# Merging the three DRAM key scratch tensors of the gated cross-attention kernel into one shared by both layers

A Trainium2 kernel in raw Bass, reviewed for correctness before it was run.

## The reference

~~~python
import numpy as np
import jax
import jax.numpy as jnp
def _softmax(x, axis=-1):
    return jax.nn.softmax(x, axis=axis)
def _gelu(x):
    return jax.nn.gelu(x, approximate=True)
def _silu(x):
    return jax.nn.silu(x)
def _sigmoid(x):
    return jax.nn.sigmoid(x)
def _layernorm(x, axis=-1, eps=1e-05):
    m = jnp.mean(x, axis=axis, keepdims=True)
    v = jnp.var(x, axis=axis, keepdims=True)
    return (x - m) / jnp.sqrt(v + eps)
def _scatter_add(tgt, idx, src, axis=0):
    return tgt.at[idx].add(src)
def _segment_sum(src, seg, n):
    return jax.ops.segment_sum(src, seg, n)
kernel_name = 'mk_flamingo_gated_d2_seqx_r8_9cfdcd'
def setup_inputs(seed: int=0):
    np.random.seed(seed)
    _w = jnp.asarray
    def _rec_inputs():
        import jax
        import jax.numpy as jnp
        _rk = jax.random.key(seed)
        x = 7.22e-05 + 1 * jax.random.normal(jax.random.fold_in(_rk, 1), (16, 128, 256), jnp.float32)
        _lenS = 128 - jax.random.randint(jax.random.fold_in(_rk, 7), (16,), 0, max(1, 128 // 4) + 1, jnp.int32)
        _lenS2 = 128 - jax.random.randint(jax.random.fold_in(_rk, 8), (16,), 0, max(1, 128 // 4) + 1, jnp.int32)
        _ctx_512P = jax.random.normal(jax.random.fold_in(_rk, 11), (16, 16, 64), jnp.float32)
        _ctx_512c = jax.random.dirichlet(jax.random.fold_in(_rk, 511), 0.3 * jnp.ones((16,), jnp.float32), (16, 128))
        _ctx_512t = jnp.einsum('bsk,bkd->bsd', _ctx_512c, _ctx_512P)
        _ctx_512t = _ctx_512t * jax.lax.rsqrt(jnp.mean(jnp.square(_ctx_512t)) + 1e-12) * 0.953939
        ctx_512 = -0.000514642 + 1.00011 * (_ctx_512t + 0.3 * jax.random.normal(jax.random.fold_in(_rk, 611), (16, 128, 64), jnp.float32))
        _g = jax.random.normal(jax.random.fold_in(_rk, 9001), (2, 2), jnp.float32)
        _g = jnp.sign(_g) * jnp.maximum(jnp.abs(_g), 1.0) + (_g == 0) * 1.0
        g_xattn = _g[0]
        g_ffn = _g[1]
        return (x, ctx_512, g_xattn, g_ffn)
    x, ctx_512, g_xattn, g_ffn = _rec_inputs()
    def _L0_xattn_setup():
        import jax, jax.numpy as jnp
        import numpy as np
        import math
        D_MODEL = 256
        N_HEADS = 16
        N_GROUPS = 4
        HEADS_PER_GROUP = N_HEADS // N_GROUPS
        HEAD_DIM = D_MODEL // N_HEADS
        B, S = (2, 256)
        key = jax.random.key(seed)
        k1, k2, k3, k4, k5 = jax.random.split(key, 5)
        q = jax.random.normal(k1, (B, S, D_MODEL), dtype=jnp.float32)
        k = jax.random.normal(k2, (B, S, N_GROUPS * HEAD_DIM), dtype=jnp.float32)
        v = jax.random.normal(k3, (B, S, N_GROUPS * HEAD_DIM), dtype=jnp.float32)
        lim = 1.0 / math.sqrt(D_MODEL)
        Wc = jax.random.uniform(k4, (D_MODEL, D_MODEL), minval=-lim, maxval=lim, dtype=jnp.float32)
        bc = jax.random.uniform(k5, (D_MODEL,), minval=-lim, maxval=lim, dtype=jnp.float32)
        return {'q': q, 'k': k, 'v': v, 'Wc': Wc, 'bc': bc}
    _L0_xattn_all = _L0_xattn_setup()
    _L0_xattn_in = {k: v for k, v in _L0_xattn_all.items() if k in ('Wc', 'bc')}
    del _L0_xattn_all
    def _L0_ffn_setup():
        import jax, jax.numpy as jnp
        import numpy as np
        def _sparsify_2to4(h):
            B, S, I = h.shape
            g = h.reshape(B, S, I // 4, 4)
            a = jnp.abs(g)
            _, idx = jax.lax.top_k(a, 2)
            pos = jnp.arange(4)
            mask = (pos == idx[..., 0:1]) | (pos == idx[..., 1:2])
            return (g * mask.astype(g.dtype)).reshape(B, S, I)
        key = jax.random.key(seed)
        k1, k2, k3, k4 = jax.random.split(key, 4)
        B, S, H, I = (4, 256, 256, 1024)
        x = jax.random.normal(k1, (B, S, H), dtype=jnp.float32)
        w_gate = jax.random.normal(k2, (H, I), dtype=jnp.float32) / np.sqrt(H)
        w_up = jax.random.normal(k3, (H, I), dtype=jnp.float32) / np.sqrt(H)
        w_down = jax.random.normal(k4, (I, H), dtype=jnp.float32) / np.sqrt(I)
        return {'x': x, 'w_gate': w_gate, 'w_up': w_up, 'w_down': w_down}
    _L0_ffn_all = _L0_ffn_setup()
    _L0_ffn_in = {k: v for k, v in _L0_ffn_all.items() if k in ('w_gate', 'w_up', 'w_down')}
    del _L0_ffn_all
    def _L1_xattn_setup():
        import jax, jax.numpy as jnp
        import numpy as np
        import math
        NUM_Q_HEADS = 32
        NUM_KV_HEADS = 8
        key = jax.random.key(seed)
        k1, k2, k3 = jax.random.split(key, 3)
        B, S, E = (2, 256, 256)
        kv_E = NUM_KV_HEADS * (E // NUM_Q_HEADS)
        q = jax.random.normal(k1, (B, S, E), dtype=jnp.float32)
        k = jax.random.normal(k2, (B, S, kv_E), dtype=jnp.float32)
        v = jax.random.normal(k3, (B, S, kv_E), dtype=jnp.float32)
        return {'q': q, 'k': k, 'v': v}
    _L1_xattn_all = _L1_xattn_setup()
    _L1_xattn_in = {k: v for k, v in _L1_xattn_all.items() if k in ()}
    del _L1_xattn_all
    def _L1_ffn_setup():
        import jax, jax.numpy as jnp
        import numpy as np
        B, S, DIM = (2, 256, 256)
        INTER = 176
        E = 8
        K = 2
        SHARED = 1
        ROUTE_SCALE = 1.0
        def _expert(xt, w1, w2, w3, cw=None):
            h = jax.nn.silu((xt @ w1.T).astype(jnp.float32)) * (xt @ w3.T).astype(jnp.float32)
            if cw is not None:
                h = cw[:, None] * h
            return h.astype(xt.dtype) @ w2.T
        key = jax.random.key(seed)
        ks = jax.random.split(key, 9)
        bf = lambda k, shape: (jax.random.normal(k, shape, dtype=jnp.float32) * 0.02).astype(jnp.bfloat16)
        return {'x': jax.random.normal(ks[0], (B, S, DIM), dtype=jnp.float32).astype(jnp.bfloat16), 'gate_w': jax.random.normal(ks[1], (E, DIM), dtype=jnp.float32) * 0.02, 'gate_b': jax.random.normal(ks[2], (E,), dtype=jnp.float32) * 0.01, 'w1': bf(ks[3], (E, INTER, DIM)), 'w2': bf(ks[4], (E, DIM, INTER)), 'w3': bf(ks[5], (E, INTER, DIM)), 'sw1': bf(ks[6], (SHARED * INTER, DIM)), 'sw2': bf(ks[7], (DIM, SHARED * INTER)), 'sw3': bf(ks[8], (SHARED * INTER, DIM))}
    _L1_ffn_all = _L1_ffn_setup()
    _L1_ffn_in = {k: v for k, v in _L1_ffn_all.items() if k in ('gate_w', 'gate_b', 'w1', 'w2', 'w3', 'sw1', 'sw2', 'sw3')}
    del _L1_ffn_all
    return {'x': x, 'ctx_512': ctx_512, 'g_xattn': g_xattn, 'g_ffn': g_ffn, 'L0_xattn_Wc': _L0_xattn_in['Wc'], 'L0_xattn_bc': _L0_xattn_in['bc'], 'L0_ffn_w_gate': _L0_ffn_in['w_gate'], 'L0_ffn_w_up': _L0_ffn_in['w_up'], 'L0_ffn_w_down': _L0_ffn_in['w_down'], 'L1_ffn_gate_w': _L1_ffn_in['gate_w'], 'L1_ffn_gate_b': _L1_ffn_in['gate_b'], 'L1_ffn_w1': _L1_ffn_in['w1'], 'L1_ffn_w2': _L1_ffn_in['w2'], 'L1_ffn_w3': _L1_ffn_in['w3'], 'L1_ffn_sw1': _L1_ffn_in['sw1'], 'L1_ffn_sw2': _L1_ffn_in['sw2'], 'L1_ffn_sw3': _L1_ffn_in['sw3']}
def reference(x, ctx_512, g_xattn, g_ffn, L0_xattn_Wc, L0_xattn_bc, L0_ffn_w_gate, L0_ffn_w_up, L0_ffn_w_down, L1_ffn_gate_w, L1_ffn_gate_b, L1_ffn_w1, L1_ffn_w2, L1_ffn_w3, L1_ffn_sw1, L1_ffn_sw2, L1_ffn_sw3):
    import jax
    import jax.numpy as jnp
    def _L0_xattn_ref(q, k, v, Wc, bc):
        import jax, jax.numpy as jnp
        import numpy as np
        import math
        D_MODEL = 256
        N_HEADS = 16
        N_GROUPS = 4
        HEADS_PER_GROUP = N_HEADS // N_GROUPS
        HEAD_DIM = D_MODEL // N_HEADS
        B, S = (2, 256)
        b, s, _ = q.shape
        qh = q.reshape(b, s, N_GROUPS, HEADS_PER_GROUP, HEAD_DIM).transpose(0, 2, 3, 1, 4)
        kh = k.reshape(b, s, N_GROUPS, HEAD_DIM).transpose(0, 2, 1, 3)
        vh = v.reshape(b, s, N_GROUPS, HEAD_DIM).transpose(0, 2, 1, 3)
        scale = 1.0 / math.sqrt(HEAD_DIM)
        scores = jnp.einsum('bghsd,bgtd->bghst', qh, kh) * scale
        probs = jax.nn.softmax(scores, axis=-1)
        out = jnp.einsum('bghst,bgtd->bghsd', probs, vh)
        out = out.transpose(0, 3, 1, 2, 4).reshape(b, s, D_MODEL)
        return out @ Wc.T + bc
    def _L0_ffn_ref(x, w_gate, w_up, w_down):
        import jax, jax.numpy as jnp
        import numpy as np
        def _sparsify_2to4(h):
            B, S, I = h.shape
            g = h.reshape(B, S, I // 4, 4)
            a = jnp.abs(g)
            _, idx = jax.lax.top_k(a, 2)
            pos = jnp.arange(4)
            mask = (pos == idx[..., 0:1]) | (pos == idx[..., 1:2])
            return (g * mask.astype(g.dtype)).reshape(B, S, I)
        h = jax.nn.silu(jnp.einsum('bsh,hi->bsi', x, w_gate)) * jnp.einsum('bsh,hi->bsi', x, w_up)
        h_sparse = _sparsify_2to4(h)
        return jnp.einsum('bsi,ih->bsh', h_sparse, w_down)
    def _L1_xattn_ref(q, k, v):
        import jax, jax.numpy as jnp
        import numpy as np
        import math
        NUM_Q_HEADS = 32
        NUM_KV_HEADS = 8
        B, S, E = q.shape
        H, KV = (NUM_Q_HEADS, NUM_KV_HEADS)
        D = E // H
        G = H // KV
        scale = math.sqrt(D)
        qh = q.reshape(B, S, KV, G, D).transpose(0, 2, 3, 1, 4)
        kh = k.reshape(B, S, KV, D).transpose(0, 2, 1, 3)
        vh = v.reshape(B, S, KV, D).transpose(0, 2, 1, 3)
        scores = jnp.einsum('bkgsd,bktd->bkgst', qh, kh) / scale
        weights = jax.nn.softmax(scores, axis=-1)
        out = jnp.einsum('bkgst,bktd->bkgsd', weights, vh)
        return out.transpose(0, 3, 1, 2, 4).reshape(B, S, E)
    def _L1_ffn_ref(x, gate_w, gate_b, w1, w2, w3, sw1, sw2, sw3):
        import jax, jax.numpy as jnp
        import numpy as np
        B, S, DIM = (2, 256, 256)
        INTER = 176
        E = 8
        K = 2
        SHARED = 1
        ROUTE_SCALE = 1.0
        def _expert(xt, w1, w2, w3, cw=None):
            h = jax.nn.silu((xt @ w1.T).astype(jnp.float32)) * (xt @ w3.T).astype(jnp.float32)
            if cw is not None:
                h = cw[:, None] * h
            return h.astype(xt.dtype) @ w2.T
        Bx, Sx, D = x.shape
        xt = x.reshape(-1, D)
        T = xt.shape[0]
        scores = xt.astype(jnp.float32) @ gate_w.T
        scores = jnp.sqrt(jax.nn.softplus(scores))
        biased = scores + gate_b
        _, idx = jax.lax.top_k(biased, K)
        weights = jnp.take_along_axis(scores, idx, axis=1) * ROUTE_SCALE
        cw = jnp.einsum('tk,tke->te', weights, jax.nn.one_hot(idx, E, dtype=jnp.float32))
        y = jnp.zeros((T, D), dtype=xt.dtype)
        for e in range(E):
            y = y + _expert(xt, w1[e], w2[e], w3[e], cw[:, e])
        z = _expert(xt, sw1, sw2, sw3)
        return (y + z).reshape(Bx, Sx, D)
    x = x + jnp.tanh(g_xattn[0]) * _L0_xattn_ref(_layernorm(x, axis=-1), ctx_512, ctx_512, L0_xattn_Wc, L0_xattn_bc)
    x = x + jnp.tanh(g_ffn[0]) * _L0_ffn_ref(_layernorm(x, axis=-1), L0_ffn_w_gate, L0_ffn_w_up, L0_ffn_w_down)
    x = x + jnp.tanh(g_xattn[1]) * _L1_xattn_ref(_layernorm(x, axis=-1), ctx_512, ctx_512)
    x = x + jnp.tanh(g_ffn[1]) * _L1_ffn_ref(_layernorm(x, axis=-1), L1_ffn_gate_w, L1_ffn_gate_b, L1_ffn_w1, L1_ffn_w2, L1_ffn_w3, L1_ffn_sw1, L1_ffn_sw2, L1_ffn_sw3)
    return x
_drawn_inputs = setup_inputs
def setup_inputs(seed=0):
    import zlib
    import numpy as np
    out = dict(_drawn_inputs(seed))
    spreads = {'g_ffn': (-1.0, 0.6)}
    factors = {'L1_ffn_gate_w': 4.297,
     'L1_ffn_gate_b': 8.0,
     'L1_ffn_w1': 3.741,
     'L1_ffn_w2': 3.654,
     'L1_ffn_w3': 3.664,
     'L1_ffn_sw1': 5.124,
     'L1_ffn_sw2': 5.081,
     'L1_ffn_sw3': 5.065}
    for name, (base, spread) in spreads.items():
        noise = np.random.default_rng([zlib.crc32(name.encode()), seed]).standard_normal(out[name].shape)
        drawn = base * np.exp(spread * noise) if base else spread * noise
        out[name] = jnp.asarray(drawn.astype(out[name].dtype))
    for name, factor in factors.items():
        out[name] = (out[name] * factor).astype(out[name].dtype)
    return out
~~~

## The kernel before

This version passed the check below.

Parts that the change does not touch are left out, as marked.

~~~python
from contextlib import ExitStack
import numpy as np
import concourse.bass as bass
from concourse import mybir
ALU = mybir.AluOpType
ACT = mybir.ActivationFunctionType
F32 = mybir.dt.float32
F32R = mybir.dt.float32r
BF16 = mybir.dt.bfloat16
AX = mybir.AxisListType
def flamingo_block(nc, x, ctx_kv, ctx_t, g_x, g_f, wc_t, bc, w_up, w_down, gate_w_t, gate_b, w13, w2, out):
    B, T, D = x.shape
    C = ctx_kv.shape[2]
    P = 128
    assert T == P and D == 2 * P and C == 64
    KT = D // P
    G0, HD0 = 4, 16
    G1, HD1 = 8, 8
    HPG = 4
    BLK = 32
    ROW = BLK // 2
    I0 = w_down.shape[0]
    E = gate_b.shape[0]
    EI = 176
    I1 = (E + 1) * EI
    NT1 = -(-I1 // P)
    PAIR = 2 * EI
    EPS = 1e-5
    LEAD = 4
    NX = 6
    assert I0 == 8 * P and E == 8
    ctx = ExitStack()
    with ctx:
        def sb(name, shape, dt=F32):
            return ctx.enter_context(nc.sbuf_tensor(name, shape, dt))
        def sem(name):
            return ctx.enter_context(nc.semaphore(name))
# ... lines 38 to 47 left out
        gate_raw = sb("gate_raw", [P, KT, E])
        gb = sb("gb", [P, E])
        bcg = sb("bcg", [P, D])
        graw = sb("graw", [P, 4])
        tg = sb("tg", [P, 4])
        ident = sb("ident", [P, P])
        neg_half = sb("neg_half", [P, 1])
        half = sb("half", [P, E])
        tie = sb("tie", [P, 2, E, E], BF16)
        xr = [sb(f"xr_{s}", [P, D]) for s in range(NX)]
        v1 = [sb(f"v1_{b}", [P, G1, BLK]) for b in range(2)]
        cl = [sb(f"cl_{b}", [P, C]) for b in range(2)]
        x0 = [sb(f"x0_{b}", [P, D]) for b in range(2)]
        y = sb("y", [P, D])
        ct = [sb(f"ct_{b}", [P, C]) for b in range(2)]
        v0 = [sb(f"v0_{b}", [P, G0, BLK]) for b in range(2)]
        k0a = [sb(f"k0a_{s}", [P, G0, T], F32R) for s in range(2)]
        k0b = [sb(f"k0b_{s}", [P, G0, T], F32R) for s in range(2)]
        k1 = [sb(f"k1_{s}", [P, G1, T], F32R) for s in range(2)]
        a_stat = sb("a_stat", [P, 6])
        a_mv = sb("a_mv", [P, 2])
        a_ve = sb("a_ve", [P, 1])
        a_rs = sb("a_rs", [P, 1])
        a_xn = sb("a_xn", [P, D])
        q0a = sb("q0a", [P, HPG, G0, BLK])
        q0b = sb("q0b", [P, HPG, G0, BLK])
        q1 = sb("q1", [P, HPG, G1, BLK])
        mx = sb("mx", [P, 2, 4, HPG])
        mt = sb("mt", [2 * 4 * HPG, P], F32R)
        qt = [sb(f"qt{b}", [P, 2, HPG * T], F32R) for b in range(2)]
        pt = sb("pt", [P, G1, HPG * T])
        ot = sb("ot", [P, 2, HPG * T])
        rec = sb("rec", [P, HPG, G1])
        on = sb("on", [P, D])
        ao_hi = sb("ao_hi", [P, KT, P], F32R)
        ao_lo = sb("ao_lo", [P, KT, P], F32R)
        f_stat = sb("f_stat", [P, 6])
        f_mv = sb("f_mv", [P, 2])
        f_ve = sb("f_ve", [P, 1])
        f_rs = sb("f_rs", [P, 1])
        f_xn = sb("f_xn", [P, D])
        at_hi = [sb(f"at_hi{b}", [P, KT, P], F32R) for b in range(2)]
        at_lo = [sb(f"at_lo{b}", [P, KT, P], F32R) for b in range(2)]
        HW = NT1 * P
        work = sb("work", [P, 2 * HW + 2 * I0])
        hid = [work[:, HW * b:HW * (b + 1)] for b in range(2)]
        sg = [work[:, 2 * HW + I0 * b:2 * HW + I0 * (b + 1)] for b in range(2)]
        ht_hi = sb("ht_hi", [P, NT1, P], F32R)
        ht_lo = sb("ht_lo", [P, NT1, P], F32R)
        CH = 512
        NG = CH // 4
        pmax = sb("pmax", [P, 2, NG])
        pmin = sb("pmin", [P, 2, NG])
        lose = sb("lose", [P, 2, 2, NG], BF16)
        both = sb("both", [P, 2, NG], BF16)
        lead = sb("lead", [P, 2, NG], BF16)
        keep = sb("keep", [P, 2, CH], BF16)
        rt = sb("rt", [P, 10, E])
        cmp = sb("cmp", [P, 2, E, E], BF16)
        rank = sb("rank", [P, E])
        cw = [sb(f"cw{b}", [P, E]) for b in range(2)]
        half_bank = [[ctx.enter_context(nc.psum_tensor(f"bank{h}{b}", [P, 512], F32)) for b in range(2)]
                     for h in range(4)]
        QK, PV, UP, DOWN = half_bank
        kd0a = nc.dram_tensor("kd0a", (G0, 2, HD0, B * T), F32, kind="Internal").ap()
        kd0b = nc.dram_tensor("kd0b", (G0, HD0, B * T), F32, kind="Internal").ap()
        kd1 = nc.dram_tensor("kd1", (G1, 3, HD1, B * T), F32, kind="Internal").ap()
        names = """
        ld_kt ld_small ld_up ld_down ld_wc ld_w13 ld_w2 scratch_k0 scratch_k1
        c_mem c_sel c_oh c_tg c_hi c_kh c_kl c_lo c_vec c_late c_k1
        xb_done v0_done v1_done
        a_stats a_mvd a_veps a_rstd a_norm a_q_hi a_q_hi2 a_q_lo a_qt_ps a_qt_ps2 a_qt a_qt2
        a_m a_r a_mt_ps a_mt a_s a_e
        a_pv a_ot a_otT a_rec a_on a_onT a_aohi a_aolo a_proj a_out
        f_stats f_mvd f_veps f_rstd f_norm f_xt_ps f_at_hi f_at_lo
        f_g0 f_u0 f_g1 f_u1 f_sg0 f_sg1 f_h0 f_h1
        f_gx1 f_ux1 f_sgx1 f_hx1 f_gx2 f_ux2 f_sgx2 f_hx2 f_gx3 f_ux3 f_sgx3 f_hx3
        f_abs0 f_abs1 f_pairs0 f_pairs1 f_first0 f_first1 f_second0 f_second1 f_cmp0 f_cmp1 f_lead0 f_lead1 f_cmp2 f_cmp3 f_rank f_keep0 f_keep1 f_hm0 f_hm1
        f_sh f_lg f_sgs f_hs f_r2 f_r3 f_r4 f_r5 f_r6 f_r7 f_r8 f_r9 f_r11 f_cw
        f_t0 f_t1 f_t2 f_t3 f_th0 f_th1 f_th2 f_th3 f_tl0 f_tl1 f_tl2 f_tl3 f_y f_out
        """.split()
        S = {n: sem(n) for n in names}
        ld_x = [sem(f"ld_x{b}") for b in range(2)]
        ld_ct = [sem(f"ld_ct{b}") for b in range(2)]
        ld_m = [sem(f"ld_m{b}") for b in range(2)]
        ld_cl = [sem(f"ld_cl{b}") for b in range(2)]
        ld_k0 = [sem(f"ld_k0{s}") for s in range(2)]
        ld_k1 = [sem(f"ld_k1{s}") for s in range(2)]
        st_y = sem("st_y")
        def wait(eng, name, n):
            eng.wait_ge(S[name], n + 1)
        def wait_before(eng, name, n, back=1):
            if n >= back:
                eng.wait_ge(S[name], n + 1 - back)
        def wait_part(eng, name, n, k):
            eng.wait_ge(S[name], 8 * n + k)
        SLOT = 20000
        TIMES = {
            "Pool": {
                (0, 0): [-12726, -11933, -8176, 2795, 4595],
                (0, 1): [-14992, -14516, -10388, -1699],
                (1, 0): [19249],
                (1, 1): [20461],
                (2, 0): [36844, 36845, 48715, 48716, 53506],
                (2, 1): [36843, 36844, 39683, 39684, 39685, 40505, 41937, 41938, 41939],
                (3, 0): [57067, 57628, 58227],
                (3, 1): [58491],
                "one_hot_1": [-11725],
                "late_constants": [24996],
                "load_w13": [45000],
                "load_w2": [80360],
            },
            "Act": {
                (0, 0): [521, 2075, 5158],
                (0, 1): [867, 868, 4047, 4048],
                (1, 0): [17463, 19059, 21601, 22294, 25145, 27473, 34511, 36218],
                (1, 1): [18686, 18758, 22595, 23037, 27030, 29353, 30610, 31365, 31366, 31430, 34845, 35181],
                (2, 0): [48564, 54697, 56775, 59277, 61858],
                (2, 1): [49748, 54795, 55454, 56580, 58664, 59330],
                (3, 0): [60865, 74180, 75237],
                (3, 1): [59488, 61027, 74290, 75390, 75654, 75655, 78503],
                "prepare": [2709],
                "round_keys": [5972],
                "round_up": [38364],
                "round_down": [56819],
            },
            "PE": {
                (0, 0): [-559, 1533, 1773, 3821, 8011],
                (0, 1): [-1272, -1125, 1621, 1727, 3080, 4372, 5878, 7533, 9827, 10033],
                (1, 0): [12633, 16179, 17889, 19242, 20545, 22954, 25084, 28315, 30810, 30811],
                (1, 1): [11343, 17832, 18192, 19630, 21061, 22142, 22909, 23562, 24493, 26674, 27223, 29747],
                (2, 0): [40913, 43206, 43207, 44676, 46174, 50799, 51022, 52507, 52737, 53443],
                (2, 1): [41823, 44672, 44836, 44837, 52109, 52264, 56478, 56479],
                (3, 0): [62720, 62721, 67431, 67482, 69795, 69922, 70871],
                (3, 1): [56809, 57045, 57046, 57752, 58221, 58222, 58601, 58894, 60897, 62455, 68659, 68660, 69301, 69659, 71223, 71285, 72899, 74382, 74526, 76358, 76405, 76406],
            },
            "DVE": {
                (0, 0): [-8224, -7540, -4574, 3719, 3982, 5012, 8198],
                (0, 1): [-7873, -7778, -5383, 3095, 3886, 4635, 5254, 7725, 8138, 9437, 9689],
                (1, 0): [25738, 27325, 28964, 31426],
                (1, 1): [29304, 29487, 30476],
                (2, 0): [40158, 40701, 42725, 43673, 50585, 52980, 52981, 54646, 55617, 56053],
                (2, 1): [40607, 40972, 42519, 43997, 54331, 54366, 57026, 57561, 58994, 59696],
                (3, 0): [58299, 62408, 62442, 62736, 64117, 64749, 68087, 71940],
                (3, 1): [58839, 59684, 61673, 66074, 69280, 71861, 72107, 73343, 76365],
                "prepare": [-3234],
                "split_keys": [17241],
                "split_up": [41480],
                "split_down": [60289],
            },
        }
        units = [(0, i) for i in range(LEAD)]
        for i in range(B - LEAD):
            units += [(1, i), (0, LEAD + i)]
        units += [(1, i) for i in range(B - LEAD, B)]
        at = {u: n for n, u in enumerate(units)}
        def merge(name, halves, once=()):
            steps = []
            for n, (L, i) in enumerate(units):
                for h, half in enumerate(halves):
                    run = half(i, L)
                    next(run)
                    steps += [(SLOT * n + t, n, h, run) for t in TIMES[name][h, L]]
            steps += [(TIMES[name][part.__name__][0], -1, 0, part()) for part in once]
            for *_, run in sorted(steps, key=lambda s: s[:3]):
                next(run, None)
        def use(i):
            return i // 2 + 1
        kt_raw = pt[0:C, 4:8, :].rearrange("p g t -> p (g t)")
        kh, kl = (t[0:C, :, :].rearrange("p k n -> p (k n)") for t in (down_hi, down_lo))
        HEAD = 2 * T
        wc_raw = ot[:, 0, :].rearrange("p (k n) -> p k n", k=KT)
        up_raw = [work[:, 2 * I0 * k:2 * I0 * (k + 1)] for k in range(KT)]
        down_raw = pt[:, 4:8, :].rearrange("p g (k n) -> p (g k) n", n=D)
        block = ctx.enter_context(nc.Block())
        G = [G0, G1]
        HD = [HD0, HD1]
        @block.sync
        def _(sp):
            def load_x(i, s):
                sp.dma_start(x0[s][:, :], x[i]).then_inc(ld_x[s], 16)
            def load_ct(i, s):
                sp.dma_start(ct[s][:, :], ctx_kv[i]).then_inc(ld_ct[s], 16)
            def load_cl(i, s):
                sp.dma_start(cl[s][:, :], ctx_kv[i]).then_inc(ld_cl[s], 16)
            def first_k0(i, s, hi, lo):
                cols = slice(T * i, T * (i + 1))
                for g in range(G0):
                    rows = slice(HD0 * g, HD0 * (g + 1))
                    for r in (BLK * g, BLK * g + HD0):
                        sp.dma_start(k0a[s][r:r + HD0, g, :].bitcast(F32), hi[rows, cols]).then_inc(ld_k0[s], 16)
                    if lo is not None:
                        sp.dma_start(k0b[s][BLK * g:BLK * g + HD0, g, :].bitcast(F32), lo[rows, cols])\
                            .then_inc(ld_k0[s], 16)
            def load_k0(i, s):
                for g in range(G0):
                    sp.dma_start(k0a[s][BLK * g:BLK * (g + 1), g, :].bitcast(F32),
                                 kd0a[g].rearrange("a d (b t) -> (a d) b t", t=T)[:, i, :]).then_inc(ld_k0[s], 16)
                    sp.dma_start(k0b[s][BLK * g:BLK * g + HD0, g, :].bitcast(F32),
                                 kd0b[g].rearrange("d (b t) -> d b t", t=T)[:, i, :]).then_inc(ld_k0[s], 16)
            def load_k1(i, s):
                for g in range(G1):
                    r = BLK * (g % 4)
                    sp.dma_start(k1[s][r:r + 3 * HD1, g, :].bitcast(F32),
                                 kd1[g].rearrange("a d (b t) -> (a d) b t", t=T)[:, i, :]).then_inc(ld_k1[s], 16)
            sp.dma_start(kt_raw[:, 0:HEAD], ctx_t[:, 0:HEAD]).then_inc(S["ld_kt"], 16)
            load_x(0, 0)
            sp.dma_start(graw[:, 0:2], g_x.partition_broadcast(P)).then_inc(S["ld_small"], 16)
            sp.dma_start(graw[:, 2:4], g_f.partition_broadcast(P)).then_inc(S["ld_small"], 16)
            sp.dma_start(bcg[:, :], bc.partition_broadcast(P)).then_inc(S["ld_small"], 16)
            sp.dma_start(gb[:, :], gate_b.partition_broadcast(P)).then_inc(S["ld_small"], 16)
            sp.dma_start(gate_raw[:, :, :], gate_w_t.rearrange("(k p) e -> p k e", p=P)).then_inc(S["ld_small"], 16)
            sp.wait_ge(S["c_mem"], 9)
            sp.wait_ge(S["c_kh"], 1)
            first_k0(0, 0, kh.bitcast(F32), None)
            load_x(1, 1)
            load_ct(0, 0)
            load_ct(1, 1)
            for k in range(KT):
                sp.dma_start(up_raw[k], w_up[k * P:(k + 1) * P, :]).then_inc(S["ld_up"], 16)
            sp.wait_ge(S["c_kl"], 1)
            sp.wait_ge(S["c_oh"], 2)
            first_k0(1, 1, kh.bitcast(F32), kl.bitcast(F32))
            def stage_k0(cols):
                for a in range(2):
                    sp.dma_start(kd0a[:, a, :, cols], kh[:, cols].bitcast(F32)).then_inc(S["scratch_k0"], 16)
                sp.dma_start(kd0b.rearrange("g d n -> (g d) n")[:, cols], kl[:, cols].bitcast(F32))\
                  .then_inc(S["scratch_k0"], 16)
            def stage_keys():
                sp.wait_ge(S["c_kh"], 2)
                sp.wait_ge(S["c_kl"], 2)
                stage_k0(slice(HEAD, 2 * HEAD))
                sp.wait_ge(S["scratch_k0"], 16 * 3)
            def stage_rest():
                stage_k0(slice(2 * HEAD, B * T))
                sp.dma_start(down_raw, w_down.rearrange("(k p) n -> p k n", p=P)).then_inc(S["ld_down"], 16)
                for a, part in enumerate((kh, kh, kl)):
                    sp.dma_start(kd1[:, a], part.bitcast(F32)).then_inc(S["scratch_k1"], 16)
            def first_keys_1():
                for s in range(2):
                    load_cl(s, s)
                sp.wait_ge(S["c_k1"], 2)
                sp.wait_ge(S["scratch_k1"], 16 * 3)
                for s in range(2):
                    load_k1(s, s)
            def norm_read(L, i):
                if i + 2 < B and L == 0:
                    wait(sp, "a_norm", at[L, i])
                    wait(sp, "xb_done", i)
                    wait(sp, "v0_done", i)
                    load_x(i + 2, i % 2)
                    load_ct(i + 2, i % 2)
                elif i + 2 < B:
                    wait(sp, "v1_done", i)
                    load_cl(i + 2, i % 2)
            def keys_read(L, i):
                if i + 2 < B:
                    wait_part(sp, "a_s", at[L, i], 8)
                    if L == 0:
                        if i == 2:
                            sp.wait_ge(S["scratch_k0"], 16 * 6)
                        load_k0(i + 2, i % 2)
                    else:
                        load_k1(i + 2, i % 2)
            def maxima(L, i):
                if L == 1:
                    wait(sp, "a_mt", at[L, i])
                    b = at[L, i] % 2
                    for t in range(2):
                        rows = slice(HPG * 4 * t, HPG * 4 * (t + 1))
                        sp.dma_start(qt[b][3 * HD1:P:BLK, t, :].bitcast(F32), mt[rows, :].bitcast(F32))\
                            .then_inc(ld_m[i % 2], 16)
            def result(L, i):
                if L == 1:
                    wait(sp, "f_out", at[L, i])
                    sp.dma_start(out[i], y[:, :]).then_inc(st_y, 16)
            for t in range(len(units) + 3):
                for h, step in ((0, norm_read), (1, keys_read), (0, maxima), (3, result)):
                    if 0 <= t - h < len(units):
                        step(*units[t - h])
                if t == 0:
                    stage_keys()
                if t == 1:
                    stage_rest()
                if t == 2:
                    first_keys_1()
            sp.wait_ge(st_y, 16 * B)
        @block.gpsimd
        def _(pool):
            pool.memset(ident[:, :], 0.0).then_inc(S["c_mem"], 1)
            pool.memset(pt[:, 0, :], 0.0).then_inc(S["c_mem"], 1)
            pool.memset(q0a[:, :, :, :], 0.0).then_inc(S["c_mem"], 1)
            pool.memset(neg_half[:, :], -0.5).then_inc(S["c_mem"], 1)
            pool.wait_ge(S["c_mem"], 2)
            pool.affine_select(out=ident[:, :], in_=ident[:, :], compare_op=ALU.not_equal, fill=1.0,
                               base=0, pattern=[[-1, P]], channel_multiplier=1).then_inc(S["c_sel"], 1)
            def one_hot_rows(half_, row):
                v = pt[:, half_, :].rearrange("p (g t) -> p g t", g=4)
                return pool.affine_select(out=v, in_=v, compare_op=ALU.not_equal, fill=1.0, base=-row,
                                          pattern=[[-BLK, 4], [0, T]], channel_multiplier=1)
            one_hot_rows(0, HD0).then_inc(S["c_sel"], 1)
            for t in k0a:
                pool.memset(t[:, :, :].bitcast(F32), 0.0).then_inc(S["c_mem"], 1)
            pool.memset(q0b[:, :, :, :], 0.0).then_inc(S["c_mem"], 1)
            for t in v0:
                pool.memset(t[:, :, :], 0.0).then_inc(S["c_mem"], 1)
            pool.wait_ge(S["c_mem"], 9)
            for t in v0:
                pool.memset(t[:, :, HD0:HD0 + 1], 1.0).then_inc(S["c_sel"], 1)
            def one_hot_1():
                pool.memset(pt[:, 2, :], 0.0).then_inc(S["c_mem"], 1)
                pool.wait_ge(S["c_mem"], 10)
                one_hot_rows(2, 3 * HD1).then_inc(S["c_sel"], 1)
                yield
            def late_constants():
# ... lines 363 to 369 left out
                for t in v1:
                    for r in range(2):
                        pool.memset(t[:, 4 * r:4 * r + 4, ROW * r + HD1:ROW * r + HD1 + 1], 1.0)\
                            .then_inc(S["c_late"], 1)
                pool.affine_select(out=tie[:, 0], in_=tie[:, 0], compare_op=ALU.is_ge, fill=1.0,
# ... lines 375 to 385 left out
            def attention_1(i, L):
# ... lines 387 to 396 left out
                if L == 0:
# ... lines 398 to 407 left out
                    pool.wait_ge(ld_ct[c], 16 * use(i))
                    pool.tensor_copy(v0[c][:, :, 0:HD0], ct[c][:, :].rearrange("p (g d) -> p g d", g=G0))\
                        .then_inc(S["v0_done"], 1)
                else:
                    if i >= 2:
                        wait(pool, "a_pv", at[1, i - 2])
                    pool.wait_ge(ld_cl[c], 16 * use(i))
                    cv = cl[c][:, :].rearrange("p (g d) -> p g d", g=G1)
                    for r in range(2):
                        last = pool.tensor_copy(v1[c][:, 4 * r:4 * r + 4, ROW * r:ROW * r + HD1],
                                                cv[:, 4 * r:4 * r + 4, :])
                    last.then_inc(S["v1_done"], 1)
# ... lines 420 to 450 left out
                    pool.tensor_scalar(rt[:, 4, :], rt[:, 2, :], -1.0, None, ALU.add).then_inc(S["f_r5"], 1)
                    yield
                    wait(pool, "f_r5", i)
                    pool.tensor_tensor(rt[:, 5, :], rt[:, 1, :], rt[:, 4, :], ALU.subtract).then_inc(S["f_r6"], 1)
                    yield
                    wait(pool, "f_r6", i)
                    pool.tensor_tensor(rt[:, 6, :], rt[:, 5, :], rt[:, 7, :], ALU.add).then_inc(S["f_r9"], 1)
                    yield
                    wait(pool, "f_r4", i)
                    wait(pool, "f_r9", i)
                    pool.tensor_tensor(rt[:, 6, :], rt[:, 6, :], rt[:, 3, :], ALU.add).then_inc(S["f_r7"], 1)
                    yield
                    wait(pool, "f_r7", i)
                    pool.tensor_tensor(rt[:, 8, :], rt[:, 6, :], half[:, :], ALU.pow).then_inc(S["f_r8"], 1)
                    yield
                    wait(pool, "f_r8", i)
                    pool.tensor_tensor(rt[:, 9, :], rt[:, 8, :], gb[:, :], ALU.add).then_inc(S["f_r11"], 1)
            def ffn_2(i, L):
                yield
                n, b, c = at[L, i], at[L, i] % 2, i % 2
                if L == 0:
                    yield from losers_and_leads(1, i)
                    yield
                    drop(1, i, b)
            def load_w13():
                pool.wait_ge(S["ld_up"], 16 * KT)
                pool.dma_start(w13_r[:, :, 0:2 * I1], w13.rearrange("(k p) n -> p k n", p=P)).then_inc(S["ld_w13"], 16)
                yield
            def load_w2():
                full = (NT1 - 1) * P
                pool.wait_ge(S["c_late"], 2)
                pool.dma_start(w2_r[:, 0:NT1 - 1, :], w2[0:full].rearrange("(k p) n -> p k n", p=P))\
                    .then_inc(S["ld_w2"], 16)
                pool.dma_start(w2_r[0:I1 - full, NT1 - 1, :], w2[full:I1]).then_inc(S["ld_w2"], 16)
                yield
            merge("Pool", (attention_1, attention_2, ffn_1, ffn_2), (one_hot_1, late_constants, load_w13, load_w2))
        @block.scalar
        def _(act):
            act.dma_start(wc_raw, wc_t.rearrange("(k p) n -> p k n", p=P)).then_inc(S["ld_wc"], 16)
            act.wait_ge(S["ld_kt"], 16)
            act.activation(kh[:, 0:HEAD], kt_raw[:, 0:HEAD], ACT.Copy).then_inc(S["c_kh"], 1)
            act.dma_start(kt_raw[:, HEAD:], ctx_t[:, HEAD:]).then_inc(S["ld_kt"], 16)
            act.wait_ge(S["c_kl"], 1)
            act.wait_ge(S["c_oh"], 1)
            for g in range(G0):
                act.dma_start(k0b[0][BLK * g:BLK * g + HD0, g, :].bitcast(F32),
                              kl[HD0 * g:HD0 * (g + 1), 0:T].bitcast(F32)).then_inc(ld_k0[0], 16)
            def prepare():
                act.wait_ge(S["ld_small"], 16 * 5)
                act.activation(tg[:, :], graw[:, :], ACT.Tanh).then_inc(S["c_tg"], 1)
                act.activation(gate_hi, gate_raw[:, :, :], ACT.Copy).then_inc(S["c_hi"], 1)
                act.wait_ge(S["ld_wc"], 16)
                act.activation(wc_hi[:, :, :], wc_raw, ACT.Copy).then_inc(S["c_hi"], 1)
                yield
            def round_keys():
                act.wait_ge(S["ld_kt"], 16 * 2)
                act.activation(kh[:, HEAD:], kt_raw[:, HEAD:], ACT.Copy).then_inc(S["c_kh"], 1)
                yield
            def round_up():
                act.wait_ge(S["ld_up"], 16 * KT)
                for k in range(KT):
                    act.activation(up_hi[:, k, :], up_raw[k], ACT.Copy).then_inc(S["c_hi"], 1)
                yield
            def round_down():
                act.wait_ge(S["scratch_k1"], 16 * 3)
                for s in range(2):
                    act.wait_ge(ld_k0[s], 16 * 3 * G0)
                act.wait_ge(S["ld_down"], 16)
                act.activation(down_hi[:, :, :], down_raw, ACT.Copy).then_inc(S["c_hi"], 1)
                yield
            def attention_1(i, L):
                yield
                n, b, c = at[L, i], at[L, i] % 2, i % 2
                d = HD[L]
                wait(act, "a_norm", n)
                xv = a_xn[:, :].rearrange("p (g j d) -> p j g d", g=G[L], j=HPG)
                if i:
                    wait(act, "a_mt_ps" if L == 0 else "a_qt_ps2", at[0, i - 1] if L == 0 else i - 1)
                if L == 0:
                    act.activation(q0a[:, :, :, 0:d].bitcast(F32R), xv, ACT.Copy).then_inc(S["a_q_hi"], 1)
                    yield
                    act.activation(q0b[:, :, :, 0:d].bitcast(F32R), xv, ACT.Copy).then_inc(S["a_q_hi2"], 1)
                else:
                    if i == 0:
                        act.wait_ge(S["c_late"], 12)
                    act.activation(q1[:, :, :, 0:d].bitcast(F32R), xv, ACT.Copy).then_inc(S["a_q_hi"], 1)
                    yield
                    act.activation(q1[:, :, :, 2 * d:3 * d].bitcast(F32R), xv, ACT.Copy).then_inc(S["a_q_hi2"], 1)
                yield
                wait(act, "a_qt_ps", n)
                act.activation(qt[b][:, 0, :], QK[0][:, :], ACT.Copy).then_inc(S["a_qt"], 1)
                if L == 1:
                    yield
                    wait(act, "a_qt_ps2", i)
                    act.activation(qt[b][:, 1, :], QK[1][:, :], ACT.Copy).then_inc(S["a_qt2"], 1)
            def attention_2(i, L):
                yield
                n, b, c = at[L, i], at[L, i] % 2, i % 2
                yield
                wait(act, "a_mt_ps", n)
                if L == 0:
                    act.activation(qt[b][:, 1, :], PV[0][:, :], ACT.Copy).then_inc(S["a_mt"], 1)
                else:
                    act.activation(mt[:, :], PV[0][0:2 * 4 * HPG, 0:P], ACT.Copy).then_inc(S["a_mt"], 1)
                step = 8 // G[L]
                for g in range(G[L]):
                    yield
                    wait_part(act, "a_s", n, step * (g + 1))
                    act.activation(pt[:, g, :], PV[g % 2][:, :], ACT.Exp, scale=float(HD[L]) ** -0.5)\
                       .then_inc(S["a_e"], step)
                yield
                wait(act, "a_pv", n)
                act.activation(ot[:, 0, :], PV[0][:, :], ACT.Copy).then_inc(S["a_ot"], 1)
                yield
                if L == 0:
                    wait(act, "a_onT", i)
                    act.activation(ao_hi[:, :, :], PV[0][:, 0:D].rearrange("p (k t) -> p k t", k=KT), ACT.Copy)\
                       .then_inc(S["a_aohi"], 1)
            def ffn_1(i, L):
                yield
                n, b, c = at[L, i], at[L, i] % 2, i % 2
                wait(act, "f_xt_ps", n)
                act.activation(at_hi[b][:, :, :], UP[0][:, 0:D].rearrange("p (k t) -> p k t", k=KT), ACT.Copy)\
                   .then_inc(S["f_at_hi"], 1)
                if L == 0:
                    for c in range(2):
                        yield
                        wait(act, f"f_g{c}", i if c else n)
                        act.activation(sg[b][:, CH * c:CH * (c + 1)], UP[0][:, :], ACT.Silu)\
# ... lines 580 to 584 left out
                else:
# ... lines 586 to 600 left out
                    act.activation(sg[b][:, 0:PAIR], UP[0][:, 0:PAIR], ACT.Silu).then_inc(S["f_sg0"], 1)
            def hidden_t(n, t, b, cols):
                wait(act, f"f_t{t}", n)
                act.activation(ht_hi[:, 4 * t:4 * t + cols // P, :],
                               DOWN[b][:, 0:cols].rearrange("p (k t) -> p k t", t=P), ACT.Copy)\
                   .then_inc(S[f"f_th{t}"], 1)
            def ffn_2(i, L):
# ... lines 608 to 628 left out
        def _(pe):
# ... lines 630 to 640 left out
            def attention_1(i, L):
# ... lines 642 to 659 left out
                def k_count(L, i):
                    return 16 * 8 * use(i) + (16 * 4 if L == 0 else 0)
                k_ = (k0a if L == 0 else k1)[c]
                order = [(j, t) for t in range(tiles) for j in range(HPG)]
                for m, (j, t) in enumerate(order):
                    yield
                    if m == 0:
                        pe.wait_ge((ld_k0 if L == 0 else ld_k1)[c], k_count(L, i))
                        wait(pe, "a_qt", n)
                        if L == 1:
# ... lines 670 to 675 left out
            def attention_2(i, L):
# ... lines 677 to 688 left out
                for g in range(G[L]):
# ... lines 690 to 697 left out
                    if L == 0:
                        pe.matmul(o, k0a[c][:, g, :], qt[b][:, 0, :], start=True, stop=False)
                        last = pe.matmul(o, k0b[c][:, g, :], qt[b][:, 1, :], start=False, stop=True)
                    else:
                        last = pe.matmul(o, k1[c][:, g, :], qt[b][:, g // 4, :], start=True, stop=True)
# ... lines 703 to 707 left out
                for t in range(tiles):
                    if t:
                        yield
                    for g in range(4):
                        last = pe.matmul(PV[0][BLK * g:BLK * (g + 1), :], vv[:, 4 * t + g, :], pt[:, 4 * t + g, :],
                                         start=t == 0, stop=t == tiles - 1, skip_group_check=True)
                last.then_inc(S["a_pv"], 1)
# ... lines 715 to 740 left out
            def ffn_1(i, L):
                yield
                n, b, c = at[L, i], at[L, i] % 2, i % 2
                if i == 0:
# ... lines 745 to 747 left out
                    else:
                        pe.wait_ge(S["ld_w13"], 16)
                if n:
                    before, j = units[n - 1]
# ... lines 752 to 794 left out
            def ffn_2(i, L):
                yield
                n, b, c = at[L, i], at[L, i] % 2, i % 2
                if i == 0:
# ... lines 799 to 801 left out
                    else:
                        pe.wait_ge(S["ld_w2"], 32)
                def down(ks, w_hi, w_lo, first, last_):
                    for k in ks:
# ... lines 806 to 877 left out
        def _(dve):
            dve.wait_ge(S["c_sel"], 2)
            for s in range(2):
                dve.tensor_copy(k0b[s][:, :, :], pt[:, 0, :].rearrange("p (g t) -> p g t", g=4)).then_inc(S["c_oh"], 1)
            dve.wait_ge(S["c_kh"], 1)
            dve.tensor_tensor(kl[:, 0:HEAD], kt_raw[:, 0:HEAD], kh[:, 0:HEAD].bitcast(F32), ALU.subtract)\
               .then_inc(S["c_kl"], 1)
            def prepare():
# ... lines 886 to 899 left out
            def split_keys():
                dve.wait_ge(S["c_kh"], 2)
                dve.tensor_tensor(kl[:, HEAD:], kt_raw[:, HEAD:], kh[:, HEAD:].bitcast(F32), ALU.subtract)\
                   .then_inc(S["c_kl"], 1)
                yield
# ... lines 905 to 927 left out
            def attention_1(i, L):
# ... lines 929 to 942 left out
                order = [(j, t) for t in range(G[L] // 4) for j in range(HPG)]
                for m, (j, t) in enumerate(order):
                    yield
                    wait_part(dve, "a_m", n, step * (m + 1))
                    if L == 0:
                        o = q0b[:, j, :, HD0:HD0 + 1].rearrange("p g o -> p (g o)")
                    else:
                        o = mx[:, t, :, j]
# ... lines 951 to 995 left out
            def compare(c, n, i, b):
                cols = slice(CH * c, CH * (c + 1))
                if c:
                    wait(dve, "f_keep0", i)
                else:
                    wait_before(dve, "f_keep1", i)
                wait(dve, f"f_abs{c}", i)
                a = sg[b][:, cols].rearrange("p (a e n) -> p a e n", a=2, e=2)
                dve.tensor_tensor(lose[:, :, 0, :], a[:, :, 0, :], a[:, :, 1, :], ALU.is_lt)\
                   .then_inc(S[f"f_first{c}"], 1)
# ... lines 1006 to 1019 left out
            def ffn_1(i, L):
# ... lines 1021 to 1031 left out
                if L == 0:
                    for c in range(2):
                        yield
                        cols = slice(CH * c, CH * (c + 1))
                        wait(dve, f"f_sg{c}", i if c else n)
                        wait(dve, f"f_u{c}", i if c else n)
                        dve.tensor_tensor(hid[b][:, cols], UP[1][:, :], sg[b][:, cols], ALU.mult)\
                           .then_inc(S[f"f_h{c}"], 1)
                        if c == 0:
# ... lines 1041 to 1044 left out
                else:
# ... lines 1046 to 1070 left out
                    expert_pair(UP[1], b, 0, n)
            def hidden_t(n, t, b, cols):
                wait(dve, f"f_th{t}", n)
                r = slice(4 * t, 4 * t + cols // P)
                dve.tensor_tensor(ht_lo[:, r, :], DOWN[b][:, 0:cols].rearrange("p (k t) -> p k t", t=P),
                                  ht_hi[:, r, :].bitcast(F32), ALU.subtract).then_inc(S[f"f_tl{t}"], 1)
            def ffn_2(i, L):
# ... lines 1078 to 1109 left out
_IN = ["x", "ctx_kv", "ctx_t", "g_x", "g_f", "wc_t", "bc", "w_up", "w_down", "gate_w_t", "gate_b", "w13", "w2"]
def kernel(x, ctx_512, g_xattn, g_ffn, L0_xattn_Wc, L0_xattn_bc, L0_ffn_w_gate, L0_ffn_w_up, L0_ffn_w_down,
# ... lines 1112 to 1114 left out
    E, EI, D = L1_ffn_w1.shape
# ... lines 1116 to 1133 left out
    args = [nc.dram_tensor(f"in_{k}", arrays[f"in_{k}"].shape, mybir.dt.from_np(arrays[f"in_{k}"].dtype),
                           kind="ExternalInput").ap() for k in _IN]
    out = nc.dram_tensor("out", arrays["in_x"].shape, F32, kind="ExternalOutput").ap()
    flamingo_block(nc, *args, out)
    return run_bass_kernel_spmd(nc, [arrays], core_ids=[0]).results[0]["out"]
~~~

## The change

The split keys (high, high, low parts) were staged in DRAM twice: once in a layer-0 layout (`kd0a`, `kd0b`) and once in a layer-1 layout (`kd1`). The change keeps one tensor `kd` of shape (3, C, B*T) and lets each layer's key load pick its group rows out of it with a strided source. This removes three staging DMAs, two DRAM tensors and the semaphore `scratch_k1`. Its waits move to the full count of `scratch_k0`.

~~~diff
--- before.py
+++ after.py
@@ -108,13 +108,11 @@
         cw = [sb(f"cw{b}", [P, E]) for b in range(2)]
         half_bank = [[ctx.enter_context(nc.psum_tensor(f"bank{h}{b}", [P, 512], F32)) for b in range(2)]
                      for h in range(4)]
         QK, PV, UP, DOWN = half_bank
-        kd0a = nc.dram_tensor("kd0a", (G0, 2, HD0, B * T), F32, kind="Internal").ap()
-        kd0b = nc.dram_tensor("kd0b", (G0, HD0, B * T), F32, kind="Internal").ap()
-        kd1 = nc.dram_tensor("kd1", (G1, 3, HD1, B * T), F32, kind="Internal").ap()
+        kd = nc.dram_tensor("kd", (3, C, B * T), F32, kind="Internal").ap()
         names = """
-        ld_kt ld_small ld_up ld_down ld_wc ld_w13 ld_w2 scratch_k0 scratch_k1
+        ld_kt ld_small ld_up ld_down ld_wc ld_w13 ld_w2 scratch_k0
         c_mem c_sel c_oh c_tg c_hi c_kh c_kl c_lo c_vec c_late c_k1
         xb_done v0_done v1_done
         a_stats a_mvd a_veps a_rstd a_norm a_q_hi a_q_hi2 a_q_lo a_qt_ps a_qt_ps2 a_qt a_qt2
         a_m a_r a_mt_ps a_mt a_s a_e
@@ -240,17 +238,16 @@
                         sp.dma_start(k0b[s][BLK * g:BLK * g + HD0, g, :].bitcast(F32), lo[rows, cols])\
                             .then_inc(ld_k0[s], 16)
             def load_k0(i, s):
                 for g in range(G0):
-                    sp.dma_start(k0a[s][BLK * g:BLK * (g + 1), g, :].bitcast(F32),
-                                 kd0a[g].rearrange("a d (b t) -> (a d) b t", t=T)[:, i, :]).then_inc(ld_k0[s], 16)
-                    sp.dma_start(k0b[s][BLK * g:BLK * g + HD0, g, :].bitcast(F32),
-                                 kd0b[g].rearrange("d (b t) -> d b t", t=T)[:, i, :]).then_inc(ld_k0[s], 16)
+                    keys = kd[:, HD0 * g:HD0 * (g + 1), :].rearrange("a d (b t) -> a d b t", t=T)[:, :, i, :]
+                    sp.dma_start(k0a[s][BLK * g:BLK * (g + 1), g, :].bitcast(F32), keys[0:2]).then_inc(ld_k0[s], 16)
+                    sp.dma_start(k0b[s][BLK * g:BLK * g + HD0, g, :].bitcast(F32), keys[2]).then_inc(ld_k0[s], 16)
             def load_k1(i, s):
                 for g in range(G1):
                     r = BLK * (g % 4)
                     sp.dma_start(k1[s][r:r + 3 * HD1, g, :].bitcast(F32),
-                                 kd1[g].rearrange("a d (b t) -> (a d) b t", t=T)[:, i, :]).then_inc(ld_k1[s], 16)
+                                 kd[:, HD1 * g:HD1 * (g + 1), :].rearrange("a d (b t) -> a d b t", t=T)[:, :, i, :]).then_inc(ld_k1[s], 16)
             sp.dma_start(kt_raw[:, 0:HEAD], ctx_t[:, 0:HEAD]).then_inc(S["ld_kt"], 16)
             load_x(0, 0)
             sp.dma_start(graw[:, 0:2], g_x.partition_broadcast(P)).then_inc(S["ld_small"], 16)
             sp.dma_start(graw[:, 2:4], g_f.partition_broadcast(P)).then_inc(S["ld_small"], 16)
@@ -268,27 +265,23 @@
             sp.wait_ge(S["c_kl"], 1)
             sp.wait_ge(S["c_oh"], 2)
             first_k0(1, 1, kh.bitcast(F32), kl.bitcast(F32))
             def stage_k0(cols):
-                for a in range(2):
-                    sp.dma_start(kd0a[:, a, :, cols], kh[:, cols].bitcast(F32)).then_inc(S["scratch_k0"], 16)
-                sp.dma_start(kd0b.rearrange("g d n -> (g d) n")[:, cols], kl[:, cols].bitcast(F32))\
-                  .then_inc(S["scratch_k0"], 16)
+                for a, part in enumerate((kh, kh, kl)):
+                    sp.dma_start(kd[a, :, cols], part[:, cols].bitcast(F32)).then_inc(S["scratch_k0"], 16)
             def stage_keys():
                 sp.wait_ge(S["c_kh"], 2)
                 sp.wait_ge(S["c_kl"], 2)
                 stage_k0(slice(HEAD, 2 * HEAD))
                 sp.wait_ge(S["scratch_k0"], 16 * 3)
             def stage_rest():
                 stage_k0(slice(2 * HEAD, B * T))
                 sp.dma_start(down_raw, w_down.rearrange("(k p) n -> p k n", p=P)).then_inc(S["ld_down"], 16)
-                for a, part in enumerate((kh, kh, kl)):
-                    sp.dma_start(kd1[:, a], part.bitcast(F32)).then_inc(S["scratch_k1"], 16)
             def first_keys_1():
                 for s in range(2):
                     load_cl(s, s)
                 sp.wait_ge(S["c_k1"], 2)
-                sp.wait_ge(S["scratch_k1"], 16 * 3)
+                sp.wait_ge(S["scratch_k0"], 16 * 6)
                 for s in range(2):
                     load_k1(s, s)
             def norm_read(L, i):
                 if i + 2 < B and L == 0:
@@ -511,9 +504,9 @@
                 for k in range(KT):
                     act.activation(up_hi[:, k, :], up_raw[k], ACT.Copy).then_inc(S["c_hi"], 1)
                 yield
             def round_down():
-                act.wait_ge(S["scratch_k1"], 16 * 3)
+                act.wait_ge(S["scratch_k0"], 16 * 6)
                 for s in range(2):
                     act.wait_ge(ld_k0[s], 16 * 3 * G0)
                 act.wait_ge(S["ld_down"], 16)
                 act.activation(down_hi[:, :, :], down_raw, ACT.Copy).then_inc(S["c_hi"], 1)
~~~

## The check

The check is the build for the chip, then a run in the instruction-level simulator with its race detector on. The run must end, and the outputs must be finite and agree with the reference within bounds. The ways it can end:

A. it passes
B. a data race: two accesses to the same memory (SBUF, PSUM or DRAM) that nothing orders, a PSUM bank conflict among them
C. a semaphore race: a wait that different increments can meet, or an increment or clear that is not ordered with a wait and can change what the wait sees
D. deadlock or hang: instructions wait on each other for ever, whether the build finds the cycle, the simulator stops, or the run times out
E. NaN or inf turns up in an output or on the way
F. wrong values: finite, but they differ from the reference by more than the check allows
G. a read of memory that was never written or still holds another tile's data, or an access out of bounds
H. the build refuses the kernel: no space, an operand or instruction that the hardware rules do not allow, or a check of the builder such as low-precision accumulation
I. the chip stops the program with an error

## The review, before the run

Sizes used: B = 16, T = 128, C = 64, `HEAD = 2 * T` = 256, B*T = 2048.

**Contents of `kd` (least trusted).** The only writer is `stage_k0`, through `sp.dma_start(kd[a, :, cols], part[:, cols].bitcast(F32))`. It is called twice. `stage_keys` passes `slice(HEAD, 2 * HEAD)`, columns 256..511. `stage_rest` passes `slice(2 * HEAD, B * T)`, columns 512..2047. No call covers columns 0..255.

Layer 0 never needed those columns from DRAM. Batches 0 and 1 get their keys straight from `kh` and `kl` through `first_k0` (and the Act queue's `k0b[0]` loads). The first `load_k0` is for batch 2, columns 256..383.

Layer 1 does need them. `first_keys_1` runs `for s in range(2): load_k1(s, s)`, and `load_k1(i, s)` takes `[:, :, i, :]` of the (b t) split. For i = 0 that is columns 0..127, and for i = 1 columns 128..255.

The old code filled them with the full-width `sp.dma_start(kd1[:, a], part.bitcast(F32))`. The change deletes that loop without a replacement. All 16 key DMAs for the first two layer-1 units therefore read DRAM that nothing has written.

`kd` is `kind="Internal"`, so no input fills it. The simulator gives NaN there. It would enter rows r..r+23 of `k1[0]` and `k1[1]`, then the score matmuls of units (1,0) and (1,1), `pt` through Exp, and out[0] and out[1]. The semaphore wait is no defence, since it counts finished DMAs and not covered columns.

**Counts on `scratch_k0`.** `stage_keys` issues 3 DMAs and waits for 48 before any further one is issued, so that wait is unambiguous. `stage_rest` brings the total to 96. `first_keys_1`, `round_down` and the i == 2 branch of `keys_read` all wait for 96, which is every increment. Safe.

**Order of layer-0 loads.** `load_k0(2, 0)` comes at t = 1 and `load_k0(3, 1)` at t = 2. Both stay inside columns 256..511, which the wait for 48 covers. From batch 4 on the wait for 96 applies. Safe.

**`kh`/`kl` overwritten by `down_hi`/`down_lo`.** `round_down` now waits `scratch_k0` at 96, which covers all six staging reads. `ld_k0[s]` at 16*3*4 = 192 covers the direct reads of the first two batches: 8 + 4 DMAs per slot. Safe for `down_hi`. The body of `split_down` is not shown and is unchanged.

**Layout.** `kd[0]` and `kd[1]` are high and `kd[2]` is low. `keys[0:2]` flattened gives 16 high rows, then the same 16 again: the old (a d) order. `keys[2]` is the 16 low rows. For layer 1, [3, 8, 128] flattens to high, high, low in 24 rows. Columns 256 and above hold the right values.

**DMA shapes.** The destination is [24, 128] or [32, 128], and the source is three-dimensional because a and d no longer merge. The previous version already paired unequal shapes: `kd1[:, a]` of (8, 8, 2048) with a (64, 2048) source, and `qt[b][3 * HD1:P:BLK, t, :]` with 16 rows of `mt`. Partition steps stay in dim 0 on the SBUF side. A leading source dim of 2 or 3 uses fewer DMA engines (the Trainium skill, "DMA: Bandwidth & Descriptors"), which costs speed only. The completion count still reaches 16.

**Key-slot reuse.** `ld_k0` and `ld_k1` still get 8 DMAs per load, so `k_count` holds. Reloads stay behind `a_s`.

**Deadlock.** No new wait asks for more than 96, and all six staging DMAs are issued before SP reaches `first_keys_1`. None found.

The failure is the never-written read. It may be reported at the read or as NaN later. Zero-filled DRAM would instead give wrong values in the first two batches.

Chances: A 2%, B 2%, C 1%, D 1%, E 39%, F 5%, G 48%, H 2%, I 0%.

Forecast: G

## The result

The version produced NaN or inf.

~~~text
NonfiniteError: kd has 3072 nan elements, 100%
~~~

## The repair

A later version passed the same check. Against the failing version:

~~~diff
--- before.py
+++ after.py
@@ -269,24 +269,25 @@
                 for a, part in enumerate((kh, kh, kl)):
                     sp.dma_start(kd[a, :, cols], part[:, cols].bitcast(F32)).then_inc(S["scratch_k0"], 16)
             def stage_keys():
                 sp.wait_ge(S["c_kh"], 2)
                 sp.wait_ge(S["c_kl"], 2)
                 stage_k0(slice(HEAD, 2 * HEAD))
                 sp.wait_ge(S["scratch_k0"], 16 * 3)
             def stage_rest():
                 stage_k0(slice(2 * HEAD, B * T))
+                stage_k0(slice(0, HEAD))
                 sp.dma_start(down_raw, w_down.rearrange("(k p) n -> p k n", p=P)).then_inc(S["ld_down"], 16)
             def first_keys_1():
                 for s in range(2):
                     load_cl(s, s)
                 sp.wait_ge(S["c_k1"], 2)
-                sp.wait_ge(S["scratch_k0"], 16 * 6)
+                sp.wait_ge(S["scratch_k0"], 16 * 9)
                 for s in range(2):
                     load_k1(s, s)
             def norm_read(L, i):
                 if i + 2 < B and L == 0:
                     wait(sp, "a_norm", at[L, i])
                     wait(sp, "xb_done", i)
                     wait(sp, "v0_done", i)
                     load_x(i + 2, i % 2)
                     load_ct(i + 2, i % 2)
@@ -499,19 +500,19 @@
                 act.wait_ge(S["ld_kt"], 16 * 2)
                 act.activation(kh[:, HEAD:], kt_raw[:, HEAD:], ACT.Copy).then_inc(S["c_kh"], 1)
                 yield
             def round_up():
                 act.wait_ge(S["ld_up"], 16 * KT)
                 for k in range(KT):
                     act.activation(up_hi[:, k, :], up_raw[k], ACT.Copy).then_inc(S["c_hi"], 1)
                 yield
             def round_down():
-                act.wait_ge(S["scratch_k0"], 16 * 6)
+                act.wait_ge(S["scratch_k0"], 16 * 9)
                 for s in range(2):
                     act.wait_ge(ld_k0[s], 16 * 3 * G0)
                 act.wait_ge(S["ld_down"], 16)
                 act.activation(down_hi[:, :, :], down_raw, ACT.Copy).then_inc(S["c_hi"], 1)
                 yield
             def attention_1(i, L):
                 yield
                 n, b, c = at[L, i], at[L, i] % 2, i % 2
                 d = HD[L]
~~~

## Which parts matter

Each of these was run through the same check:

- only the part of the repair at lines 278 to 278 (from `sp.dma_start(down_raw, w_down.rearrange("(k p) n -> p k n", p=P)).then`) of the failing version: failed with a semaphore race ("SemaphoreRace: SP (I-138) waits for semaphore $107 scratch_k0 >= 96, which can be met by SP (I-113) (incremented it to 64), SP (I-114) (incremented it to 80), SP (I-115) (incremented it to 96) and also by SP (I-116) (incremented it to 112), SP (I-117) (incremented it to 128), SP (I-118) (incremented it to 144): on hardware the wait may pass after either.")
- only the part of the repair at lines 283 to 283 (from `sp.wait_ge(S["scratch_k0"], 16 * 6)`) of the failing version: deadlocked ("DeadlockException: Deadlock detected! / simulate(): machine quiescent with 29 timeline(s) still parked — deadlock: /   core 0 I-135: parked on SemWait { wait: SyncWait { sync_type: semaphore, id: 107, ant_name: Some("scratch_k0"), wait_mode: sem_ge_imm, wait_value: Some(144), wait_reg: None }, receive_overhead_ns: 0 }")
- only the part of the repair at lines 508 to 508 (from `act.wait_ge(S["scratch_k0"], 16 * 6)`) of the failing version: produced NaN or inf, as before
- the repair without its part at lines 278 to 278 (from `sp.dma_start(down_raw, w_down.rearrange("(k p) n -> p k n", p=P)).then`) of the failing version: deadlocked ("DeadlockException: Deadlock detected! / simulate(): machine quiescent with 26 timeline(s) still parked — deadlock: /   core 0 I-135: parked on SemWait { wait: SyncWait { sync_type: semaphore, id: 107, ant_name: Some("scratch_k0"), wait_mode: sem_ge_imm, wait_value: Some(144), wait_reg: None }, receive_overhead_ns: 0 }")
- the repair without its part at lines 283 to 283 (from `sp.wait_ge(S["scratch_k0"], 16 * 6)`) of the failing version: failed with a semaphore race ("SemaphoreRace: SP (I-138) waits for semaphore $107 scratch_k0 >= 96, which can be met by SP (I-113) (incremented it to 64), SP (I-114) (incremented it to 80), SP (I-115) (incremented it to 96) and also by SP (I-116) (incremented it to 112), SP (I-117) (incremented it to 128), SP (I-118) (incremented it to 144): on hardware the wait may pass after either.")
- the repair without its part at lines 508 to 508 (from `act.wait_ge(S["scratch_k0"], 16 * 6)`) of the failing version: failed with a semaphore race ("SemaphoreRace: Activation (I-1612) waits for semaphore $107 scratch_k0 >= 96, which can be met by SP (I-113) (incremented it to 64), SP (I-114) (incremented it to 80), SP (I-115) (incremented it to 96) and also by SP (I-116) (incremented it to 112), SP (I-117) (incremented it to 128), SP (I-118) (incremented it to 144): on hardware the wait may pass after either.")

## Why

**The fault.** The shared tensor `kd` is never written in columns 0 to 255, yet layer 1 reads them for batches 0 and 1.

`kd` has one writer, `sp.dma_start(kd[a, :, cols], part[:, cols].bitcast(F32))` inside `stage_k0`. With T = 128, `HEAD = 2 * T` is 256. `stage_keys` calls it with `slice(HEAD, 2 * HEAD)`, columns 256 to 511. `stage_rest` calls it with `slice(2 * HEAD, B * T)`, columns 512 to 2047. These ranges were right for layer 0 alone, because `first_k0` and the Act queue load batches 0 and 1 directly from `kh` and `kl`.

Layer 1 used to read `kd1`, which the deleted loop filled at full width: `sp.dma_start(kd1[:, a], part.bitcast(F32))`. After the change, `first_keys_1` runs `load_k1(0, 0)` and `load_k1(1, 1)` on `kd`, columns 0 to 127 and 128 to 255.

**The message.** One `load_k1` DMA reads 3 parts × 8 rows × 128 columns = 3072 elements. A `load_k0` DMA reads 4096 (`keys[0:2]`) or 2048 (`keys[2]`). So "kd has 3072 nan elements, 100%" fits exactly one layer-1 key load lying wholly in never-written columns, which the simulator fills with NaN. All 16 first loads have that shape, so the message alone does not say which one was reported.

The semaphore wait does not help. The six staging DMAs do raise `scratch_k0` to 96, and `first_keys_1` passes correctly by count. The count says that six DMAs finished, not which columns they covered.

**The repair.** `stage_k0(slice(0, HEAD))` in `stage_rest` is the cure: it puts the missing data into `kd`. It adds three DMAs, so the full count becomes 9 × 16 = 144, and the two changed waits follow from that.

- With the new call alone, SP I-138 waits for 96 while six DMAs are in flight above 48. Any three of them can meet it, so the wait no longer proves that a given one has landed. The result is a semaphore race.
- With 144 in `first_keys_1` but no new call, SP parks for ever. In code order the only increments come from `stage_keys` (after t = 0) and `stage_rest` (after t = 1), both on SP before the wait (after t = 2). They total 96. No other engine holds the waiter up; the missing increments exist nowhere. The parked instruction is I-135, three below I-138, which matches the three absent DMAs and identifies I-138 as this same wait.
- With 144 in `round_down` alone, the NaN stays as before. That line supplies no data.
- The repair without the `round_down` line races on Activation I-1612. That wait guards `down_hi`, whose memory `kh` views, against being overwritten while staging DMAs still read it.

So the `round_down` and `first_keys_1` edits have no part in the NaN, but both are needed once the third call exists.

The `16 * 6` left in `keys_read` at i == 2 is safe. Unit (0, 2) reaches it at t = 3, after SP has already waited for 144 at t = 2.

**A smaller candidate, not run.** Calling `stage_k0(slice(0, 2 * HEAD))` in `stage_keys` would cover the gap with the same six DMAs, leaving every count at 48 and 96. `c_kh` and `c_kl` at 2 already cover those columns.

## On a chip

It would do harm on a chip too: the semaphore count is met, so the layer-1 scores of batches 0 and 1 would be computed from whatever the unwritten DRAM held, with nothing to stop the run. This rests on the code; what such DRAM would contain is not shown.

## The review in hindsight

The review named the cause and the place but chose another letter: G, where the result is E. The deciding step was listing the column ranges of both calls: "No call covers columns 0..255", then setting `load_k1` for i = 0 and 1 against them.

The flaw is in the last step. The review wrote "The simulator gives NaN there" and then "It may be reported at the read or as NaN later", treating a report at the read as a case for G. Never-written DRAM that is filled with NaN and read as float32, as `kd` is here, is caught by a finiteness check even when that check fires on the DMA's source, and the message does name `kd` itself. Its own sentence about NaN already pointed to E.

The counts it checked for the failing version hold when read against the code. The failing run bears out only the waits passed before the NaN read, the one in `first_keys_1` among them. It does not test the wait in `round_down`: with 144 there alone, a count that is never reached, the run still ended at the NaN.

## What to carry to other kernels

When two scratch buffers are merged, list the index ranges that the surviving writers cover and set them against the ranges of every reader, above all where one consumer had a bypass for its first trips. A semaphore at its full count shows that the DMAs finished, not that they covered what is read. When the cure adds DMAs on a semaphore, recount every wait on it: the old value becomes a race where the added DMAs can still be in flight at that wait together with those it counts (not where the waiting engine has already waited for the full count), and a raised value without the new DMAs is a deadlock.
